# A change to a kernel

A Trainium2 kernel in raw Bass. Each change is traced through the code before it is run; then its result is given, and at the end why.

## The inputs

The reference program's inputs, by name, type and shape:

~~~text
x: float32 [32, 128, 128]
ctx_1024: float32 [32, 128, 128]
mask_BxS2_bf1: bool [32, 128]
mask_BxS_ik0: int32 [32, 128]
L0_xattn_Wq: float32 [128, 128]
L0_xattn_bq: float32 [128]
L0_xattn_Wk: float32 [128, 128]
L0_xattn_bk: float32 [128]
L0_xattn_Wv: float32 [128, 128]
L0_xattn_bv: float32 [128]
L0_xattn_Wo: float32 [128, 128]
L0_xattn_bo: float32 [128]
L0_ffn_w_gate: float32 [128, 8]
L0_ffn_w1: float32 [8, 128, 512]
L0_ffn_w2: float32 [8, 512, 128]
L1_xattn_Wq: float32 [128, 1024]
L1_xattn_Wkv: float32 [128, 2048]
L1_xattn_Wout: float32 [1024, 128]
L1_xattn_bout: float32 [128]
L1_ffn_w1: float32 [128, 512]
L1_ffn_b1: float32 [512]
L1_ffn_w2: float32 [512, 128]
L1_ffn_b2: float32 [128]
~~~

## The kernel

This version passes the check below. Parts that the changes do not touch are left out, as marked.

~~~python
import concourse.bass as bass
from concourse import mybir
from contextlib import ExitStack
FP32 = mybir.dt.float32
FP32R = mybir.dt.float32r
BF16 = mybir.dt.bfloat16
U8 = mybir.dt.uint8
U32 = mybir.dt.uint32
I32 = mybir.dt.int32
ALU = mybir.AluOpType
ACT = mybir.ActivationFunctionType
AXX = mybir.AxisListType.X
NB = 32
P = 128
NH = 16
G = 4
NU = NH // G
DH0 = P // NH
DH1 = 64
INNER = NH * DH1
PAIRS = INNER // P
NE = 8
HC = 4
REPS = 4
TILE = 2 * P
REGION = NB * P + TILE
MAX_TILES = 2 * NB * P // TILE + NE
EPS = 1e-5
FILL0 = 1e8
FILL1 = 1e6
def bf16_parts(value):
    import numpy as np
    parts, rest = [], np.float32(value)
    for _ in range(3):
        bits = np.array([rest], np.float32).view(np.uint32)
        part = ((bits + 0x7FFF + ((bits >> 16) & 1)) & 0xFFFF0000).astype(np.uint32).view(np.float32)[0]
        parts.append(float(part))
        rest = np.float32(rest - part)
    return parts
def over_steps(engine, step, first, last, ahead, behind=2):
    loop_start = (behind + 1) // 2
    loop_end = (NB - 1 - ahead) // 2
    for n in range(first, 2 * loop_start):
        step(n, n % 2)
    with engine.Fori(loop_start, loop_end) as i:
        step(i * 2, 0)
        step(i * 2 + 1, 1)
    for n in range(2 * loop_end, last + 1):
        step(n, n % 2)
def exists(m):
    return not isinstance(m, int) or 0 <= m < NB
def loads(m, p):
    return 8 * (m - p) + 16
def is_first(n):
    return isinstance(n, int) and n == -1
def wait(engine, semaphore, value):
    if isinstance(value, int) and value <= 0:
        return
    engine.wait_ge(semaphore, value)
def build(nc, x, ctx_in, mask_keys, mask_queries, wq0, bq0, wk0, bk0, wv0, bv0, wo0, bo0,
          gate_w, moe_w1, moe_w2, wq1, wkv1, wout1, bout1, ffn_w1, ffn_b1, ffn_w2, ffn_b2, out, c_dram, xs, ys):
    ctx = ExitStack()
    with ctx:
        def sb(name, shape, dt=FP32):
            return ctx.enter_context(nc.sbuf_tensor(name, shape, dt))
        def sem(name):
            return ctx.enter_context(nc.semaphore(name))
        ctx.enter_context(nc.allow_non_contiguous_dma(reason="small bias and weight layouts"))
        bank = [ctx.enter_context(nc.psum_tensor(f"bank{i}", [P, 512], FP32)) for i in range(8)]
        S_BANK, T_BANK = bank[0:2], bank[2:4]
        Y_BANK = (bank[4], bank[5], bank[6], bank[4])
# ... lines 72 to 82 left out
        zero = sb("zero", [P, P])
        X = sb("X", [P, NB, P])
# ... lines 85 to 91 left out
        brow_f = sb("brow_f", [1, 5, 3, P])
        brow_b = sb("brow_b", [1, 4, 3, P], BF16)
        brow = sb("brow", [P, 4, P], BF16)
        mk_bc = sb("mk_bc", [P, NB * P], U8)
        mk3 = sb("mk3", [3, NB * P], U8)
        mk_rows = sb("mk_rows", [P, NB * P], BF16)
# ... lines 98 to 101 left out
        YT = sb("YT", [P, 2, NH, P])
        VZ = YT
        KT1, QT1 = YT[:, :, 0:PAIRS, :], YT[:, :, PAIRS:, :]
        wqk1 = sb("wqk1", [P, 2, INNER])
        wv1 = sb("wv1", [P, INNER])
        wout = sb("wout", [P, PAIRS, P])
        gw = sb("gw", [P, NE])
        w1 = sb("w1", [P, NE, HC * P])
        w2 = sb("w2", [P, NE, HC, P])
        f1 = sb("f1", [P, HC * P])
        f2 = sb("f2", [P, HC, P])
        fb1 = sb("fb1", [P, HC])
# ... lines 114 to 117 left out
        XN = sb("XN", [P, 2, P])
        CX = sb("CX", [P, 2, P])
        XCT = sb("XCT", [P, 2, 2, P])
        QF = sb("QF", [P, 2, NU, P])
        HF = sb("HF", [P, 2, NU, P])
        QS = sb("QS", [P, 2, NU, P], FP32R)
        QC, KC, PARTS = QF[:, 0, 0, :], QF[:, 1, 0, :], HF[:, 0, :, :]
        KBD = sb("KBD", [P, 2, NU, G, P], FP32R)
        wide = sb("wide", [P, 2 * 2 * PAIRS, P])
        XK = wide[:, 0:2, :]
        V1 = wide[:, 0:2 * PAIRS, :].rearrange("p (a k) s -> p a (k s)", a=2).rearrange("p a (h d) -> p a h d", h=NH)
        OT = wide[:, 2 * PAIRS:, :].rearrange("p (a k) s -> p a k s", a=2)
        OT0 = sb("OT0", [P, 2, P])
        RB = sb("RB", [P, P])
# ... lines 132 to 134 left out
        PR = sb("PR", [P, NU, G * P])
        PT = sb("PT", [P, 2, G * P])
        PTC = w1[:, 0:NU, :]
        XND = sb("XND", [P, P])
        XDT = sb("XDT", [P, P])
        H = sb("H", [P, 2, HC, P])
# ... lines 141 to 161 left out
        slot = sb("slot", [P, 2, NB], U32)
        XL, XT, YB = (PR[:, k, 0:TILE].rearrange("p (h s) -> p h s", h=2) for k in range(3))
        gidx = sb("gidx", [P, 2, 2], U32)
        GY = QF[:, 0, :, :].rearrange("p (a i) s -> p a i s", a=2)
        acc = QF[:, 1, 0:2, :]
        ld_bias, ld_mask, ld_w0, ld_w1, ld_ffn = (sem(s) for s in ("ld_bias", "ld_mask", "ld_w0", "ld_w1", "ld_ffn"))
        ld_bqk, ld_gate, ld_x0, ld_x1, ld_x, ld_w2, ld_mq = (
            sem(s) for s in ("ld_bqk", "ld_gate", "ld_x0", "ld_x1", "ld_x", "ld_w2", "ld_mq"))
        const_ready, pool_self, dve_self = (sem(s) for s in ("const_ready", "pool_self", "dve_self"))
        set_pe, set_copy, rows_moved, bd_zeroed = (sem(s) for s in ("set_pe", "set_copy", "rows_moved", "bd_zeroed"))
        rows_zeroed = sem("rows_zeroed")
        c_ready, c_stored = (sem(s) for s in ("c_ready", "c_stored"))
        wq_scaled = sem("wq_scaled")
        parts_ready, out_stored = sem("parts_ready"), [sem("out_stored0"), sem("out_stored1")]
        def wait_apart(engine, *counts):
            counts = [(s, v if isinstance(v, int) else engine.to_reg(v)) for s, v in counts]
            engine.wait_ge(const_ready, 1)
            for s, v in counts:
                wait(engine, s, v)
        def names(prefix, words):
            return {w: sem(f"{prefix}_{w}") for w in words.split()}
# ... lines 183 to 185 left out
        rt = names("rt", "stat var veps rstd xn kept tr xct lg lgc top8 topi tope hot chosen cnt place next picked slots "
                         "placed sc0 sc1 zeroed counts tiles final gap egap")
# ... lines 188 to 191 left out
        x_v = x.rearrange("b s d -> s b d")
        flat_mask = mask_keys.rearrange("b s -> (b s)")
        def norm_dve_stats(dve, s, prev_x, m, p):
            if prev_x is not None:
                wait(dve, prev_x, m + 1)
            nc.vector.bn_stats(stats[:, p, :], X[:, m, :]).then_inc(s["stat"], 1)
            wait_apart(dve, (s["stat"], m + 1), (s["rstd"], m - 1))
            nc.vector.bn_aggr(mv[:, p, :], stats[:, p, :]).then_inc(s["var"], 1)
        def norm_pool(pool, s, m, p):
            p = 2 if s is d or s is rt else p
            wait_apart(pool, (s["var"], m + 1))
            nc.gpsimd.tensor_scalar(veps[:, p, :], mv[:, p, 1:2], EPS, None, ALU.add).then_inc(s["veps"], 1)
            wait(pool, s["veps"], m + 1)
            wait(pool, s["xn"], m if s is d or s is rt else m - 1)
            nc.gpsimd.tensor_tensor(rstd[:, p, :], veps[:, p, :], expo[:], ALU.pow).then_inc(s["rstd"], 1)
        def norm_dve_apply(dve, s, m, p):
            wait(dve, s["rstd"], m + 1)
            wait(dve, s["tr"], m - 1)
            nc.vector.tensor_scalar(XN[:, p, :], X[:, m, :], mv[:, p, 0:1], rstd[:, p, :],
                                    ALU.subtract, ALU.mult).then_inc(s["xn"], 1)
        def norm_alone_stats(dve, s, prev, m):
            wait_apart(dve, (prev, m + 1))
            nc.vector.bn_stats(stats[:, 2, :], X[:, bass.ds(m, 1), :].rearrange("p o d -> p (o d)")).then_inc(s["stat"], 1)
            wait_apart(dve, (s["stat"], m + 1), (s["rstd"], m))
            nc.vector.bn_aggr(mv[:, 2, :], stats[:, 2, :]).then_inc(s["var"], 1)
        def norm_alone_apply(dve, s, m):
            wait(dve, s["rstd"], m + 1)
            wait(dve, s["tr"], m)
            if s is rt:
                wait(dve, s["kept"], m)
            nc.vector.tensor_scalar(XND[:], X[:, bass.ds(m, 1), :].rearrange("p o d -> p (o d)"), mv[:, 2, 0:1],
                                    rstd[:, 2, :], ALU.subtract, ALU.mult).then_inc(s["xn"], 1)
        def load_ctx(sp, s, m, p):
            wait(sp, s["tr"], m - 1)
            sp.dma_start(CX[:, p, :], ctx_in[m]).then_inc(s[f"ctx{p}"], 16)
        def zero_last_tile(engine, e):
            fill = engine.value_load(fill_row[0:1, e:e + 1], min_val=e * REGION, max_val=e * REGION + NB * P)
            engine.dma_start(xs[bass.ds(fill, TILE), :].rearrange("(k p) d -> p k d", p=P),
                             zero[:].unsqueeze(1).broadcast_to([P, 2, P])).then_inc(rt["zeroed"], 16)
        def scale_pool(pool, s, m, p, g):
            wait(pool, s["rd"], NU * m + g + 1)
            unit = PR[:, g, :].rearrange("p (j k) -> p j k", j=G)
            nc.gpsimd.tensor_tensor(unit, unit, rden[:, p, G * g:G * g + G].unsqueeze(2).broadcast_to([P, G, P]),
                                    ALU.mult).then_inc(s["nm"], 1)
        def diagonal(p):
            first = VZ[:, p, :, 0:DH0]
            (row, (step, count), inner) = first.ap
            return bass.AP(first.tensor, first.offset, [row, [step + DH0, count], inner])
        def spread(m_parity, operand):
            base = 2 * 4 * P * m_parity + 4 * P * operand
            return ys[base:base + 4 * P, :]
        def slots(n, p):
            q = 1 - p
            return [((n, p, k), (n - 1, q, k + 2) if k < 2 else (n, p, k - 2), (n - 1, q, k + 1) if k < 3 else (n, p, 0))
                    for k in range(NU)]
        @block.sync
        def _(sp):
            for src, i in ((wq0, 0), (wk0, 1)):
                sp.dma_start(nat0[:, i, :], src).then_inc(ld_w0, 16)
            sp.dma_start(X[:, 0:2, :], x_v[:, 0:2, :]).then_inc(ld_x0, 16)
            def early_loads(n):
                if n == -3:
                    for i, src in enumerate((bq0, bk0)):
                        sp.dma_start(bqk[:, i:i + 1], src.unsqueeze(1)).then_inc(ld_bqk, 16)
                    sp.dma_start(mk_bc[:, 0:4 * P], flat_mask[0:4 * P].partition_broadcast(P)).then_inc(ld_mask, 16)
                    sp.dma_start(mk3[:], flat_mask.partition_broadcast(3)).then_inc(ld_mask, 16)
                    for src, i in ((wv0, 2), (wo0, 3)):
                        sp.dma_start(nat0[:, i, :], src).then_inc(ld_w2, 16)
                    sp.dma_start(gw[:], gate_w).then_inc(ld_gate, 16)
                if n == -2:
                    sp.wait_ge(const_ready, 1)
                    sp.wait_ge(rows_zeroed, 1)
                    sp.wait_ge(parts_ready, 1)
                    for r in range(3):
                        sp.dma_start(brow[r:r + 1, :, :], brow_b[0:1, :, r, :]).then_inc(rows_moved, 16)
                if n == -1:
                    sp.dma_start(X[:, 8:20, :], x_v[:, 8:20, :]).then_inc(ld_x, 16)
                    sp.dma_start(mk_bc[:, 4 * P:], flat_mask[4 * P:].partition_broadcast(P)).then_inc(ld_x, 16)
                if n == 0:
                    sp.dma_start(X[:, 20:, :], x_v[:, 20:, :]).then_inc(ld_x, 16)
                    sp.dma_start(mq_i[:], mask_queries).then_inc(ld_mq, 16)
                if n == 1:
                    sp.dma_start(w1[:], moe_w1.rearrange("e d h -> d e h")).then_inc(ld_ffn, 16)
                if n == 2:
                    sp.dma_start(w2[:], moe_w2.rearrange("e (c p) d -> p e c d", p=P)).then_inc(ld_ffn, 16)
                if n == 3:
                    for t, src in ((wqk1[:, 0, :], wq1), (wqk1[:, 1, :], wkv1[:, 0:INNER]), (wv1[:], wkv1[:, INNER:]),
                                   (wout[:], wout1.rearrange("(c p) d -> p c d", p=P))):
                        sp.dma_start(t, src).then_inc(ld_w1, 16)
                    sp.dma_start(f1[:], ffn_w1).then_inc(ld_ffn, 16)
                    sp.dma_start(f2[:], ffn_w2.rearrange("(c p) d -> p c d", p=P)).then_inc(ld_ffn, 16)
                    sp.dma_start(fb1[:], ffn_b1.rearrange("(c p) -> p c", p=P)).then_inc(ld_ffn, 16)
                    sp.dma_start(ys[2 * NB * P:, :].rearrange("(k p) d -> p k d", p=P),
                                 zero[:].unsqueeze(1).broadcast_to([P, 2 * NE, P])).then_inc(rt["zeroed"], 16)
            def step0(n, p):
                if exists(n + 1):
                    m = n + 1
                    if isinstance(n, int) and m < 2:
                        sp.wait_ge(bd_zeroed, m + 1)
                    wait_apart(sp, (a["kw"], 16 * (m + 1)), (a["s"], NU * (m - 1)))
                    for j in range(G):
                        rows = spread(1 - p, 1).rearrange("(g j x) s -> j x g s", g=NU, j=G)[j]
                        sp.dma_start(KBD[32 * j:32 * j + 32, 1 - p, :, j, :].bitcast(FP32), rows).then_inc(a["bd"], 16)
                    wait_apart(sp, (a["qw"], 32 * (m + 1)))
                    sp.dma_start(QS[:, 1 - p, :, :].bitcast(FP32),
                                 spread(1 - p, 0).rearrange("(g x) s -> x g s", g=NU)).then_inc(a["qs"], 16)
                if exists(n + 3):
                    load_ctx(sp, a, n + 3, 1 - p)
                if isinstance(n, int):
                    early_loads(n)
                if exists(n + 2):
                    m = n + 2
                    wait_apart(sp, (a["kl"], m + 1), (a["bd"], 16 * G * (m - 1)))
                    sp.dma_start(spread(p, 1).rearrange("(c o i) s -> c o i s", o=2, i=2),
                                 PARTS[:, 0:2, :].unsqueeze(1).broadcast_to([P, 2, 2, P])).then_inc(a["kw"], 16)
                    wait_apart(sp, (a["ql"], m + 1), (a["qs"], 16 * (m - 1)))
                    for o in range(2):
                        sp.dma_start(spread(p, 0).rearrange("(c o i) s -> o c i s", o=2, i=2)[o],
                                     PARTS[:, 2 + o, :].unsqueeze(1).broadcast_to([P, 2, P])).then_inc(a["qw"], 16)
            over_steps(sp, step0, -3, NB, 3, 4)
            sp.wait_ge(c_ready, 1)
            sp.dma_start(c_dram, mq_b[:]).then_inc(c_stored, 16)
            sp.wait_ge(c_stored, 16)
            sp.wait_ge(rows_zeroed, 5)
            sp.wait_ge(rows_zeroed, 3)
            sp.wait_ge(rt["counts"], 1)
            for e in range(NE // 2):
# ... lines 319 to 322 left out
            sp.wait_ge(rt["sc1"], NB * 16)
            sp.wait_ge(rt["zeroed"], (NE + 1) * 16)
            for e in range(NE):
                shift = sp.value_load(row_shift[0:1, e:e + 1], min_val=0, max_val=e * REGION)
# ... lines 327 to 334 left out
            def step1(n, p):
                if exists(n + 2):
                    load_ctx(sp, c, n + 2, p)
                if exists(n + 1):
                    wait(sp, c["s"], NU * n)
                    for half in range(2):
                        sp.dma_start(c_rows[DH1 * half:DH1 * half + 3, 1 - p, :], c_dram[n + 1]).then_inc(c[f"mask{1 - p}"], 16)
                if exists(n - 2):
                    wait(sp, d["x"], n - 1)
                    sp.dma_start(out[n - 2], acc[:, p, :]).then_inc(out_stored[p], 16)
# ... lines 345 to 348 left out
        def _(pool):
            nc.gpsimd.memset(ident[:], 0.0).then_inc(pool_self, 1)
            nc.gpsimd.memset(patt[0:1, 3:], 0.0)
            for k in range(3):
# ... lines 353 to 355 left out
            pool.wait_ge(pool_self, 1)
            nc.gpsimd.affine_select(out=ident[:], in_=ident[:], compare_op=ALU.not_equal, fill=1.0, base=0,
                                    pattern=[[-1, P]], channel_multiplier=1).then_inc(const_ready, 1)
            nc.gpsimd.memset(ones3[:], 1.0)
            nc.gpsimd.memset(brow[:], 0.0).then_inc(rows_zeroed, 1)
            flat_kbd = KBD[:].rearrange("p a g j s -> p a (g j s)").bitcast(FP32)
            nc.gpsimd.memset(mk_rows[:].bitcast(FP32), 0.0).then_inc(rows_zeroed, 1)
            nc.gpsimd.memset(flat_kbd[:, 0, :], 0.0).then_inc(bd_zeroed, 1)
            nc.gpsimd.memset(flat_kbd[:, 1, :], 0.0).then_inc(bd_zeroed, 1)
            def late_constants(n):
                if n == -2:
                    nc.gpsimd.memset(zero[:], 0.0).then_inc(rows_zeroed, 1)
                    nc.gpsimd.iota(iota_e[:], [[1, NE]], base=0, channel_multiplier=0, allow_small_or_imprecise_dtypes=True)
                    nc.gpsimd.iota(iota_t[:], [[TILE, NB - 1]], base=TILE, channel_multiplier=0, allow_small_or_imprecise_dtypes=True)
                    nc.gpsimd.memset(onesb[:], 1.0)
                    nc.gpsimd.memset(upper[:], 1.0).then_inc(pool_self, 1)
                    nc.gpsimd.iota(next_row[:], [[REGION, NE]], base=0, channel_multiplier=0, allow_small_or_imprecise_dtypes=True)
                    nc.gpsimd.iota(region[:], [[REGION, NE]], base=0, channel_multiplier=0, allow_small_or_imprecise_dtypes=True)
                    pool.wait_ge(pool_self, 2)
                    nc.gpsimd.affine_select(out=upper[:], in_=upper[:], compare_op=ALU.is_gt, fill=0.0, base=0,
                                            pattern=[[1, P]], channel_multiplier=-1).then_inc(rows_zeroed, 1)
                if n == 1:
                    nc.gpsimd.memset(ones_row[:], 1.0)
                    nc.gpsimd.memset(c_rows[:], 0.0).then_inc(rows_zeroed, 1)
            def step0(n, p):
                if exists(n - 1):
                    wait_apart(pool, (a["rd"], n), (a["rt"], n - 1))
                    nc.gpsimd.tensor_copy(RB[:].rearrange("p (h d) -> p h d", h=NH),
                                          rden[:, 1 - p, :].unsqueeze(2).broadcast_to([P, NH, DH0])).then_inc(a["rb"], 1)
                if exists(n - 2):
                    norm_pool(pool, rt, n - 2, p)
                if exists(n + 3):
                    norm_pool(pool, a, n + 3, 1 - p)
                if isinstance(n, int):
                    late_constants(n)
                for k in (1, 2):
                    if exists(n - 4):
                        wait_apart(pool, (rt["placed"], n - 3), (rt["kept"], n - 3))
                        nc.gpsimd.indirect_dma_start(xs, bass.IndirectOffsetOnAxis(scat_idx[:, p, k - 1:k], 0), XK[:, p, :],
                                                     None).then_inc(rt[f"sc{p}"], 16)
                if exists(n - 2):
                    wait_apart(pool, (rt["xn"], n - 1), *([(rt[f"sc{p}"], 2 * loads(n - 4, p))] if exists(n - 4) else []))
                    nc.gpsimd.tensor_copy(XK[:, p, :], XND[:]).then_inc(rt["kept"], 1)
# ... lines 399 to 428 left out
        def _(act):
# ... lines 430 to 432 left out
            def read_xct(s, m, p, both, free_sem, free_count):
                M_BANK = M2_BANK if s is a else bank[7]
                act.wait_ge(s["tr"], m + 1)
                wait(act, free_sem, free_count)
                k = 2 if both else 1
                nc.scalar.activation(XCT[:, p, 0:k, :], M_BANK[:, 0:k * P].rearrange("p (k s) -> p k s", k=k),
                                     ACT.Copy).then_inc(s["xct"], 1)
            def exponentials(s, m, p, g):
                wait_apart(act, (s["mx"], NU * m + g + 1), (s["t"], NU * (m - 1) + g + 1))
                for j in range(G):
                    h = G * g + j
                    last = nc.scalar.activation(PR[:, g, j * P:(j + 1) * P], S_BANK[g % 2][:, j * P:(j + 1) * P], ACT.Exp,
                                                bias=nmx[:, p, h:h + 1], accum_out=den[:, p, h:h + 1])
                last.then_inc(s["e"], 1)
            def read_PT(s, m, g):
                act.wait_ge(s["t"], NU * m + g + 1)
                wait(act, s["pv"], NU * (m - 1) + g + 1 if s is c else NU * m + g - 1)
                nc.scalar.activation(PTC[:, g, :] if s is c else PT[:, g % 2, :], T_BANK[g % 2][:], ACT.Copy).then_inc(s["pt1"], 1)
            def step0(n, p):
                q, m, l = 1 - p, n + 1, n + 2
                if exists(l):
                    read_xct(a, l, p, True, a["v0"], l - 1)
                if exists(n):
                    exponentials(a, n, p, 0)
                if exists(l):
                    act.wait_ge(a["qc"], l + 1)
                    wait(act, a["qw"], 32 * l)
                    nc.scalar.activation(PARTS[:, 2, :].bitcast(FP32R), QC, ACT.Copy).then_inc(a["qh"], 1)
                if exists(n - 1):
                    read_PT(a, n - 1, 3)
                if exists(n):
                    exponentials(a, n, p, 1)
                if exists(n - 1):
                    act.wait_ge(a["pv"], NU * n)
                    wait(act, a["o"], n - 2)
                    nc.scalar.activation(OT0[:, q, :], bank[6][:, 0:P], ACT.Copy).then_inc(a["oT"], 1)
                if exists(n):
                    exponentials(a, n, p, 2)
                if exists(n):
                    read_PT(a, n, 1)
                    exponentials(a, n, p, 3)
                if exists(m):
                    act.wait_ge(a["v0"], m + 1)
                    wait(act, a["pv"], NU * (m - 1))
                    nc.scalar.activation(diagonal(q), bank[4][:, 2 * P:3 * P].rearrange("p (h d) -> p h d", h=NH),
                                         ACT.Copy).then_inc(a["vc"], 1)
# ... lines 479 to 496 left out
                def read_v(half):
                    act.wait_ge(c["v"], 2 * m + half + 1)
                    wait(act, c["pv"], NU * (m - 1))
                    nc.scalar.activation(V1[:, q, 8 * half:8 * half + 8, :], bank[5 + half][:].rearrange("p (h d) -> p h d", h=8),
                                         ACT.Copy).then_inc(c["vc"], 1)
                def read_heads(half):
                    act.wait_ge(c["pv"], NU * (n - 1) + 2 * half + 2)
                    wait(act, c["o"], n - 2)
                    nc.scalar.activation(OT[:, q, 4 * half:4 * half + 4, :].rearrange("p c s -> p (c s)"), bank[5 + half][:],
                                         ACT.Copy).then_inc(c["oT"], 1)
# ... lines 507 to 528 left out
        def _(dve):
            chain = [0]
            def link(ins):
                chain[0] += 1
                ins.then_inc(dve_self, 1)
                dve.wait_ge(dve_self, chain[0])
            link(nc.vector.memset(VZ[:], 0.0))
            def weights_and_masks(n):
                if n == -3:
                    dve.wait_ge(ld_bias, 64)
                    link(nc.vector.tensor_copy(brow_b[:, :, 0, :], brow_f[:, 0:4, 0, :]))
                    link(nc.vector.tensor_tensor(brow_f[:, 0:4, 1, :], brow_f[:, 0:4, 0, :], brow_b[:, :, 0, :], ALU.subtract))
                    link(nc.vector.tensor_copy(brow_b[:, :, 1, :], brow_f[:, 0:4, 1, :]))
                    nc.vector.tensor_tensor(brow_b[:, :, 2, :], brow_f[:, 0:4, 1, :], brow_b[:, :, 1, :],
                                            ALU.subtract).then_inc(parts_ready, 1)
                    dve.wait_ge(ld_x0, 16)
                if n == -2:
                    dve.wait_ge(set_pe, 1)
                    nc.vector.tensor_copy(wqkT[:].rearrange("p i c -> p (i c)"), bank[1][:, 0:2 * P]).then_inc(set_copy, 1)
                    dve.wait_ge(ld_bqk, 32)
                    dve.wait_ge(ld_mask, 32)
                    link(nc.vector.tensor_scalar(bqk[:, 0:1], bqk[:, 0:1], float(DH0) ** -0.5, None, ALU.mult))
                if n == -1:
                    dve.wait_ge(set_pe, 2)
                    nc.vector.tensor_copy(wv0T[:], bank[2][:, 0:P])
                    nc.vector.tensor_copy(wo0T[:], bank[2][:, P:2 * P])
                    link(nc.vector.tensor_copy(pcol[:], bank[2][:, 2 * P:2 * P + 1]))
                    dve.wait_ge(rows_zeroed, 2)
                    nc.vector.tensor_scalar(mk_rows[0:3, 0:4 * P], mk3[:, 0:4 * P], -1.0, pcol[0:3, 0:1],
                                            ALU.add, ALU.mult).then_inc(set_copy, 1)
                    dve.wait_ge(ld_x1, 16)
                if n == 1:
                    nc.vector.tensor_scalar(mk_rows[0:3, 4 * P:], mk3[:, 4 * P:], -1.0, pcol[0:3, 0:1],
                                            ALU.add, ALU.mult).then_inc(set_copy, 1)
                if n == 2:
                    dve.wait_ge(ld_x, 48)
                    dve.wait_ge(rows_zeroed, 4)
                if n == 3:
                    dve.wait_ge(ld_mq, 16)
                    link(nc.vector.tensor_scalar(mq_f[:, 0, :], mq_i[:], -1.0, 1.0, ALU.mult, ALU.add))
                    link(nc.vector.tensor_scalar(mq_f[:, 1, :], mq_f[:, 0, :], -FILL1, None, ALU.mult))
                    link(nc.vector.tensor_copy(mq_b[:, 0, :], mq_f[:, 1, :]))
                    link(nc.vector.tensor_tensor(mq_f[:, 2, :], mq_f[:, 1, :], mq_b[:, 0, :], ALU.subtract))
                    link(nc.vector.tensor_copy(mq_b[:, 1, :], mq_f[:, 2, :]))
                    nc.vector.tensor_tensor(mq_b[:, 2, :], mq_f[:, 2, :], mq_b[:, 1, :], ALU.subtract).then_inc(c_ready, 1)
            def row_max(s, m, p, g):
                dve.wait_ge(s["s"], NU * m + g + 1)
                nc.vector.tensor_reduce(nmx[:, p, G * g:G * g + G], S_BANK[g % 2][:].rearrange("p (j k) -> p j k", j=G),
                                        AXX, ALU.max, negate=True).then_inc(s["mx"], 1)
            def sums_reciprocal(s, m, p, g):
                dve.wait_ge(s["e"], NU * m + g + 1)
                nc.vector.reciprocal(rden[:, p, G * g:G * g + G], den[:, p, G * g:G * g + G]).then_inc(s["rd"], 1)
            def read_PT(s, m, g):
                dve.wait_ge(s["t"], NU * m + g + 1)
                wait(dve, s["pv"], NU * (m - 1) + g + 1 if s is c else NU * m + g - 1)
                nc.vector.tensor_copy(PTC[:, g, :] if s is c else PT[:, g % 2, :], T_BANK[g % 2][:]).then_inc(s["pt0"], 1)
            def step0(n, p):
                q, l = 1 - p, n + 2
# ... lines 587 to 600 left out
                    nc.vector.tensor_tensor(picked[:], hot1[:], place[:].unsqueeze(1).broadcast_to([P, 2, NE]),
                                            ALU.mult).then_inc(rt["picked"], 1)
                if exists(n - 2):
                    norm_alone_stats(dve, rt, a["x"], n - 2)
                if exists(n + 3):
                    norm_dve_stats(dve, a, None, n + 3, q)
                if exists(l):
                    dve.wait_ge(a["kq"], l + 1)
                    nc.vector.scalar_tensor_tensor(KC, bank[4][:, 0:P], bqk[:, 1:2], mk_bc[:, bass.ds(l * P, P)],
                                                   ALU.add, ALU.mult).then_inc(a["kc"], 1)
                    wait(dve, a["qh"], l)
                    nc.vector.tensor_scalar(QC, bank[4][:, P:2 * P], float(DH0) ** -0.5, bqk[:, 0:1],
                                            ALU.mult, ALU.add).then_inc(a["qc"], 1)
                if exists(n):
                    row_max(a, n, p, 1)
                if exists(l):
# ... lines 617 to 619 left out
                    dve.wait_ge(a["kh"], l + 1)
                    nc.vector.tensor_tensor(PARTS[:, 1, :].bitcast(FP32R), KC, PARTS[:, 0, :], ALU.subtract).then_inc(a["kl"], 1)
                    dve.wait_ge(a["qh"], l + 1)
                    wait(dve, a["qw"], 32 * l)
                    nc.vector.tensor_tensor(PARTS[:, 3, :].bitcast(FP32R), QC, PARTS[:, 2, :], ALU.subtract).then_inc(a["ql"], 1)
                if exists(n):
                    row_max(a, n, p, 2)
# ... lines 627 to 645 left out
                if exists(n - 3):
                    wait_apart(dve, (rt["topi"], n - 2))
                    nc.vector.tensor_copy(tope[:, :, bass.ds(n - 3, 1)], topi[:, 0:2].unsqueeze(2)).then_inc(rt["tope"], 1)
                if exists(n - 3):
                    wait(dve, rt["tope"], n - 2)
                    nc.vector.tensor_tensor(hot1[:], iota_e[:].unsqueeze(1).broadcast_to([P, 2, NE]),
                                            tope[:, :, bass.ds(n - 3, 1)].broadcast_to([P, 2, NE]), ALU.is_equal).then_inc(rt["hot"], 1)
                if exists(n):
                    read_PT(a, n, 0)
# ... lines 655 to 668 left out
                if exists(n + 3):
                    norm_dve_apply(dve, a, n + 3, q)
                if exists(n - 1):
                    dve.wait_ge(a["o"], n)
                    xrow = X[:, bass.ds(n - 1, 1), :].rearrange("p o d -> p (o d)")
                    nc.vector.tensor_tensor(xrow, M2_BANK[:, 0:P], xrow, ALU.add).then_inc(a["x"], 1)
            over_steps(dve, step0, -3, NB + 3, 3, 4)
            dve.wait_ge(rt["slots"], NB)
            dve.wait_ge(rt["next"], NB)
            dve.wait_ge(a["x"], NB)
            e_axis = iota_e[:].unsqueeze(1).broadcast_to([P, NB, NE])
            nc.vector.tensor_copy(fill_row[:], next_row[:]).then_inc(rt["counts"], 1)
            nc.vector.tensor_tensor(gap[:], topv[:, 1, :], topv[:, 0, :], ALU.subtract).then_inc(rt["gap"], 1)
            link(nc.vector.tensor_tensor(place[:], next_row[:], region[:], ALU.subtract))
            span = route[3].rearrange("p n e -> p e n")[:, :, 0:NB - 1]
# ... lines 684 to 721 left out
                def read_y(g):
                    dve.wait_ge(c["y"], NU * m + g + 1)
                    wait(dve, c["s"], NU * (m - 1))
                    nc.vector.tensor_copy(YT[:, q, G * g:G * g + G, :].rearrange("p h s -> p (h s)"),
                                          Y_BANK[g][:]).then_inc(c["yc"], 1)
                def add_experts(i, done):
                    xrow = X[:, bass.ds(n + 2, 1), :].rearrange("p o d -> p (o d)")
                    nc.vector.scalar_tensor_tensor(xrow, GY[:, p, i, :], gate[:, i, bass.ds(n + 2, 1)], xrow,
                                                   ALU.mult, ALU.add).then_inc(mix[done], 1)
# ... lines 731 to 790 left out
        def _(pe):
# ... lines 792 to 797 left out
            def late_weights(n):
                if n == -2:
                    pe.wait_ge(set_copy, 1)
                if n == -1:
                    pe.wait_ge(ld_w2, 32)
                    for i in range(2):
                        nc.tensor.transpose(bank[2][:, i * P:(i + 1) * P], nat0[:, 2 + i, :], ident[:])
                    mm(bank[2][:, 2 * P:2 * P + 1], patt[:], one1[:], start=True, stop=True).then_inc(set_pe, 1)
                if n == 3:
                    pe.wait_ge(ld_gate, 16)
                    pe.wait_ge(set_copy, 3)
                    pe.wait_ge(rows_zeroed, 4)
            def transpose_in(s, m, p, both, m_free, m_count):
                M_BANK = M2_BANK if s is a else bank[7]
                pe.wait_ge(s["xn"], m + 1)
                if both:
                    pe.wait_ge(s[f"ctx{p}"], loads(m, p))
                wait(pe, m_free, m_count)
                last = nc.tensor.transpose(M_BANK[:, 0:P], XN[:, p, :], ident[:])
                if both:
                    last = nc.tensor.transpose(M_BANK[:, P:2 * P], CX[:, p, :], ident[:])
                last.then_inc(s["tr"], 1)
            def transpose_unit(s, m, g):
                wait(pe, s["e"] if s is a else s["nm"], NU * m + g + 1)
                wait(pe, s[f"pt{g % 2}"], 2 * m + g // 2)
                for j in range(G):
                    last = nc.tensor.transpose(T_BANK[g % 2][:, j * P:(j + 1) * P], PR[:, g, j * P:(j + 1) * P], ident[:])
                last.then_inc(s["t"], 1)
            def step0(n, p):
# ... lines 827 to 829 left out
                def scores(m, p, g):
                    waits = [(a["e"], NU * m + g - 1)]
                    if g == 0:
                        waits += [(a["qs"], 16 * (m + 1)), (a["bd"], 16 * G * (m + 1))]
                    wait_apart(pe, *waits)
                    mm(S_BANK[g % 2][:].rearrange("p (j k) -> p j k", j=G), ones3[:],
                       mk_rows[:, bass.ds(m * P, P)].unsqueeze(1).broadcast_to([P, G, P]), start=True, stop=False,
                       skip_group_check=True)
                    mm(S_BANK[g % 2][:], QS[:, p, g, :], KBD[:, p, g, :, :].rearrange("p j s -> p (j s)"),
                       start=False, stop=True, skip_group_check=True).then_inc(a["s"], 1)
                def values(m, p, g):
                    wait(pe, a[f"pt{g % 2}"], 2 * m + g // 2 + 1)
                    if g == 0:
                        pe.wait_ge(a["vc"], m + 1)
                        wait(pe, a["oT"], m)
                    for j in range(G):
                        h = G * g + j
                        last = mm(bank[6][:, 0:P], VZ[:, p, h, :], PT[:, g % 2, j * P:(j + 1) * P],
                                  start=(h == 0), stop=(h == NH - 1))
                    last.then_inc(a["pv"], 1)
                def project():
                    pe.wait_ge(a["xct"], l + 1)
                    wait(pe, a["vc"], n + 1)
                    mm(bank[4][:, 0:P], wqkT[:, 1, :], XCT[:, p, 1, :], start=True, stop=True)
                    mm(bank[4][:, P:2 * P], wqkT[:, 0, :], XCT[:, p, 0, :], start=True, stop=True).then_inc(a["kq"], 1)
                for k, (scored, turned, used) in enumerate(slots(n, p)):
# ... lines 856 to 882 left out
                        nc.tensor.transpose(M2_BANK[:, 2 * P:3 * P], RB[:], ident[:]).then_inc(a["rt"], 1)
                    if k == 3 and exists(m):
                        if isinstance(n, int) and n == -1:
                            pe.wait_ge(set_copy, 2)
                            pe.wait_ge(rows_moved, 48)
                        pe.wait_ge(a["qc"], min(l + 1, NB) if isinstance(n, int) else l + 1)
                        mm(bank[4][:, 2 * P:3 * P], XCT[:, q, 1, :], wv0T[:], start=True, stop=False)
                        mm(bank[4][:, 2 * P:3 * P], ones3[:], brow[:, 0, :], start=False, stop=True).then_inc(a["v0"], 1)
                    if k == 0 and exists(l):
                        project()
                    if k == 3 and exists(n - 1):
                        wait(pe, a["oN"], n)
                        if exists(l):
                            pe.wait_ge(a["xct"], l + 1)
                        else:
                            wait(pe, a["x"], n - 1)
                        mm(M2_BANK[:, 0:P], OT0[:, q, :], wo0T[:], start=True, stop=False)
                        mm(M2_BANK[:, 0:P], ones3[:], brow[:, 1, :], start=False, stop=True).then_inc(a["o"], 1)
            over_steps(pe, step0, -3, NB + 3, 3, 4)
            pe.wait_ge(ld_ffn, 80)
            def transpose_tile(t):
                pe.wait_ge(b["xl"], t * 16 + 16)
                for k in range(2):
                    last = nc.tensor.transpose(bank[2][:, k * P:(k + 1) * P], XL[:, k, :], ident[:])
                last.then_inc(b["tr"], 1)
            pe.wait_ge(rt["tiles"], 1)
            starts = [pe.value_load(tile_start[0:1, e:e + 1], min_val=0, max_val=MAX_TILES) for e in range(NE + 1)]
            transpose_tile(0)
            for e in range(NE):
                with pe.Fori(starts[e], starts[e + 1]) as t:
                    pe.wait_ge(b["xt"], t + 1)
                    for k in range(2):
                        pe.wait_ge(b[f"hr{k}"], t)
                        for i in range(HC):
                            last = mm(bank[k][:, i * P:(i + 1) * P], w1[:, e, i * P:(i + 1) * P], XT[:, k, :], start=True, stop=True)
                        last.then_inc(b[f"h{k}"], 1)
                    transpose_tile(t + 1)
                    for k in range(2):
                        pe.wait_ge(b[f"hr{k}"], t + 1)
                        pe.wait_ge(b[f"yc{k}"], t)
                        for i in range(HC):
                            last = mm(bank[4 + k][:, 0:P], H[:, k, i, :], w2[:, e, i, :], start=(i == 0), stop=(i == HC - 1))
                        last.then_inc(b[f"y{k}"], 1)
            total = starts[NE]
            pe.wait_ge(wq_scaled, 1)
            pe.wait_ge(rows_zeroed, 5)
            def step1(n, p):
                q, m = 1 - p, n + 1
                def project_v(half):
                    if exists(n - 1):
                        wait(pe, c["oT"], 2 * (n - 1) + half + 1)
                    else:
                        pe.wait_ge(c["yc"], NU * m + half + 2)
                    mm(bank[5 + half][:], XCT[:, q, 1, :], wv1[:, 512 * half:512 * half + 512], start=True, stop=True).then_inc(c["v"], 1)
# ... lines 937 to 1038 left out
_INS = ["x", "ctx_1024", "mask_BxS2_bf1", "mask_BxS_ik0", "L0_xattn_Wq", "L0_xattn_bq", "L0_xattn_Wk", "L0_xattn_bk",
        "L0_xattn_Wv", "L0_xattn_bv", "L0_xattn_Wo", "L0_xattn_bo", "L0_ffn_w_gate", "L0_ffn_w1", "L0_ffn_w2",
        "L1_xattn_Wq", "L1_xattn_Wkv", "L1_xattn_Wout", "L1_xattn_bout", "L1_ffn_w1", "L1_ffn_b1", "L1_ffn_w2", "L1_ffn_b2"]
def kernel(**inputs):
# ... lines 1043 to 1047 left out
    for name in _INS:
        a = _np.ascontiguousarray(inputs[name])
        arrays[f"in_{name}_dram"] = a
        args.append(nc.dram_tensor(f"in_{name}_dram", a.shape, mybir.dt.from_np(a.dtype), kind="ExternalInput").ap())
    args.append(nc.dram_tensor("out_0_dram", (NB, P, P), FP32, kind="ExternalOutput").ap())
    args.append(nc.dram_tensor("query_mask_parts", (NB, 3, P), BF16, kind="Internal").ap())
    for name, rows in (("expert_inputs", NE * REGION), ("expert_outputs", MAX_TILES * TILE)):
        args.append(nc.dram_tensor(name, (rows, P), FP32, kind="Internal").ap())
# ... lines 1056 to 1059 left out
~~~

## The check

Each version is built for the chip and then run in the instruction-level simulator with its race detector on. The run must end, and the outputs must be finite and agree with the reference within bounds. A version can fail by a data race, a semaphore race, a deadlock, NaN or inf, wrong values, a read of memory that it has not written, or a refusal by the build. The simulator fills memory that was never written with NaN and refuses most reads of bytes that still belong to an earlier tile.

## Change 1, to the kernel above

~~~diff
--- before.py
+++ after.py
@@ -37,14 +37,20 @@
         parts.append(float(part))
         rest = np.float32(rest - part)
     return parts
-def over_steps(engine, step, first, last, ahead, behind=2):
+def over_steps(engine, step, first, last, ahead, behind=2, between=None):
     loop_start = (behind + 1) // 2
     loop_end = (NB - 1 - ahead) // 2
     for n in range(first, 2 * loop_start):
         step(n, n % 2)
-    with engine.Fori(loop_start, loop_end) as i:
-        step(i * 2, 0)
-        step(i * 2 + 1, 1)
+    cuts = list(range(loop_start, loop_end, 3)) + [loop_end] if between else [loop_start, loop_end]
+    for k, (low, high) in enumerate(zip(cuts, cuts[1:])):
+        if between:
+            between(k)
+        with engine.Fori(low, high) as i:
+            step(i * 2, 0)
+            step(i * 2 + 1, 1)
+    if between:
+        between(len(cuts) - 1)
     for n in range(2 * loop_end, last + 1):
         step(n, n % 2)
 def exists(m):
@@ -165,8 +171,8 @@
         GY = QF[:, 0, :, :].rearrange("p (a i) s -> p a i s", a=2)
         acc = QF[:, 1, 0:2, :]
         ld_bias, ld_mask, ld_w0, ld_w1, ld_ffn = (sem(s) for s in ("ld_bias", "ld_mask", "ld_w0", "ld_w1", "ld_ffn"))
-        ld_bqk, ld_gate, ld_x0, ld_x1, ld_x, ld_w2, ld_mq = (
-            sem(s) for s in ("ld_bqk", "ld_gate", "ld_x0", "ld_x1", "ld_x", "ld_w2", "ld_mq"))
+        ld_bqk, ld_gate, ld_x0, ld_x1, ld_x2, ld_x3, ld_mk, ld_w2, ld_mq = (
+            sem(s) for s in ("ld_bqk", "ld_gate", "ld_x0", "ld_x1", "ld_x2", "ld_x3", "ld_mk", "ld_w2", "ld_mq"))
         const_ready, pool_self, dve_self = (sem(s) for s in ("const_ready", "pool_self", "dve_self"))
         set_pe, set_copy, rows_moved, bd_zeroed = (sem(s) for s in ("set_pe", "set_copy", "rows_moved", "bd_zeroed"))
         rows_zeroed = sem("rows_zeroed")
@@ -246,9 +252,9 @@
                     for k in range(NU)]
         @block.sync
         def _(sp):
+            sp.dma_start(X[:, 0:2, :], x_v[:, 0:2, :]).then_inc(ld_x0, 16)
             for src, i in ((wq0, 0), (wk0, 1)):
                 sp.dma_start(nat0[:, i, :], src).then_inc(ld_w0, 16)
-            sp.dma_start(X[:, 0:2, :], x_v[:, 0:2, :]).then_inc(ld_x0, 16)
             def early_loads(n):
                 if n == -3:
                     for i, src in enumerate((bq0, bk0)):
@@ -258,31 +264,40 @@
                     for src, i in ((wv0, 2), (wo0, 3)):
                         sp.dma_start(nat0[:, i, :], src).then_inc(ld_w2, 16)
                     sp.dma_start(gw[:], gate_w).then_inc(ld_gate, 16)
-                if n == -2:
-                    sp.wait_ge(const_ready, 1)
-                    sp.wait_ge(rows_zeroed, 1)
-                    sp.wait_ge(parts_ready, 1)
-                    for r in range(3):
-                        sp.dma_start(brow[r:r + 1, :, :], brow_b[0:1, :, r, :]).then_inc(rows_moved, 16)
                 if n == -1:
-                    sp.dma_start(X[:, 8:20, :], x_v[:, 8:20, :]).then_inc(ld_x, 16)
-                    sp.dma_start(mk_bc[:, 4 * P:], flat_mask[4 * P:].partition_broadcast(P)).then_inc(ld_x, 16)
+                    sp.dma_start(mk_bc[:, 4 * P:12 * P], flat_mask[4 * P:12 * P].partition_broadcast(P)).then_inc(ld_mk, 16)
                 if n == 0:
-                    sp.dma_start(X[:, 20:, :], x_v[:, 20:, :]).then_inc(ld_x, 16)
+                    sp.dma_start(X[:, 8:14, :], x_v[:, 8:14, :]).then_inc(ld_x2, 16)
+                if n == 1:
+                    sp.dma_start(X[:, 14:20, :], x_v[:, 14:20, :]).then_inc(ld_x2, 16)
+                if n == 2:
+                    sp.dma_start(mk_bc[:, 12 * P:], flat_mask[12 * P:].partition_broadcast(P)).then_inc(ld_x3, 16)
                     sp.dma_start(mq_i[:], mask_queries).then_inc(ld_mq, 16)
-                if n == 1:
-                    sp.dma_start(w1[:], moe_w1.rearrange("e d h -> d e h")).then_inc(ld_ffn, 16)
-                if n == 2:
-                    sp.dma_start(w2[:], moe_w2.rearrange("e (c p) d -> p e c d", p=P)).then_inc(ld_ffn, 16)
                 if n == 3:
-                    for t, src in ((wqk1[:, 0, :], wq1), (wqk1[:, 1, :], wkv1[:, 0:INNER]), (wv1[:], wkv1[:, INNER:]),
-                                   (wout[:], wout1.rearrange("(c p) d -> p c d", p=P))):
-                        sp.dma_start(t, src).then_inc(ld_w1, 16)
+                    sp.dma_start(X[:, 20:26, :], x_v[:, 20:26, :]).then_inc(ld_x3, 16)
+            def late_loads(k):
+                if k == 0:
+                    sp.dma_start(X[:, 26:, :], x_v[:, 26:, :]).then_inc(ld_x3, 16)
+                if k in (0, 2):
+                    half = 4 * (k // 2)
+                    sp.dma_start(w1[:, half:half + 4, :], moe_w1[half:half + 4].rearrange("e d h -> d e h")).then_inc(ld_ffn, 16)
+                if k in (1, 3):
+                    half = 4 * (k // 2)
+                    sp.dma_start(w2[:, half:half + 4, :, :],
+                                 moe_w2[half:half + 4].rearrange("e (c p) d -> p e c d", p=P)).then_inc(ld_ffn, 16)
+                if k == 1:
+                    sp.dma_start(ys[2 * NB * P:, :].rearrange("(k p) d -> p k d", p=P),
+                                 zero[:].unsqueeze(1).broadcast_to([P, 2 * NE, P])).then_inc(rt["zeroed"], 16)
+                    sp.dma_start(fb1[:], ffn_b1.rearrange("(c p) -> p c", p=P)).then_inc(ld_ffn, 16)
+                if k == 2:
                     sp.dma_start(f1[:], ffn_w1).then_inc(ld_ffn, 16)
                     sp.dma_start(f2[:], ffn_w2.rearrange("(c p) d -> p c d", p=P)).then_inc(ld_ffn, 16)
-                    sp.dma_start(fb1[:], ffn_b1.rearrange("(c p) -> p c", p=P)).then_inc(ld_ffn, 16)
-                    sp.dma_start(ys[2 * NB * P:, :].rearrange("(k p) d -> p k d", p=P),
-                                 zero[:].unsqueeze(1).broadcast_to([P, 2 * NE, P])).then_inc(rt["zeroed"], 16)
+                if k == 3:
+                    for t, src in ((wqk1[:, 0, :], wq1), (wqk1[:, 1, :], wkv1[:, 0:INNER])):
+                        sp.dma_start(t, src).then_inc(ld_w1, 16)
+                if k == 4:
+                    for t, src in ((wv1[:], wkv1[:, INNER:]), (wout[:], wout1.rearrange("(c p) d -> p c d", p=P))):
+                        sp.dma_start(t, src).then_inc(ld_w1, 16)
             def step0(n, p):
                 if exists(n + 1):
                     m = n + 1
@@ -308,7 +323,12 @@
                     for o in range(2):
                         sp.dma_start(spread(p, 0).rearrange("(c o i) s -> o c i s", o=2, i=2)[o],
                                      PARTS[:, 2 + o, :].unsqueeze(1).broadcast_to([P, 2, P])).then_inc(a["qw"], 16)
-            over_steps(sp, step0, -3, NB, 3, 4)
+                if isinstance(n, int) and n == -2:
+                    sp.wait_ge(rows_zeroed, 1)
+                    sp.wait_ge(parts_ready, 1)
+                    for r in range(3):
+                        sp.dma_start(brow[r:r + 1, :, :], brow_b[0:1, :, r, :]).then_inc(rows_moved, 16)
+            over_steps(sp, step0, -3, NB, 3, 4, late_loads)
             sp.wait_ge(c_ready, 1)
             sp.dma_start(c_dram, mq_b[:]).then_inc(c_stored, 16)
             sp.wait_ge(c_stored, 16)
@@ -359,11 +379,12 @@
             nc.gpsimd.memset(ones3[:], 1.0)
             nc.gpsimd.memset(brow[:], 0.0).then_inc(rows_zeroed, 1)
             flat_kbd = KBD[:].rearrange("p a g j s -> p a (g j s)").bitcast(FP32)
-            nc.gpsimd.memset(mk_rows[:].bitcast(FP32), 0.0).then_inc(rows_zeroed, 1)
             nc.gpsimd.memset(flat_kbd[:, 0, :], 0.0).then_inc(bd_zeroed, 1)
-            nc.gpsimd.memset(flat_kbd[:, 1, :], 0.0).then_inc(bd_zeroed, 1)
             def late_constants(n):
+                if n == -3:
+                    nc.gpsimd.memset(mk_rows[:].bitcast(FP32), 0.0).then_inc(rows_zeroed, 1)
                 if n == -2:
+                    nc.gpsimd.memset(flat_kbd[:, 1, :], 0.0).then_inc(bd_zeroed, 1)
                     nc.gpsimd.memset(zero[:], 0.0).then_inc(rows_zeroed, 1)
                     nc.gpsimd.iota(iota_e[:], [[1, NE]], base=0, channel_multiplier=0, allow_small_or_imprecise_dtypes=True)
                     nc.gpsimd.iota(iota_t[:], [[TILE, NB - 1]], base=TILE, channel_multiplier=0, allow_small_or_imprecise_dtypes=True)
@@ -532,15 +553,19 @@
                 chain[0] += 1
                 ins.then_inc(dve_self, 1)
                 dve.wait_ge(dve_self, chain[0])
-            link(nc.vector.memset(VZ[:], 0.0))
+            nc.vector.memset(VZ[:, 0], 0.0)
+            def bias_rows():
+                dve.wait_ge(ld_bias, 64)
+                link(nc.vector.tensor_copy(brow_b[:, :, 0, :], brow_f[:, 0:4, 0, :]))
+                link(nc.vector.tensor_tensor(brow_f[:, 0:4, 1, :], brow_f[:, 0:4, 0, :], brow_b[:, :, 0, :], ALU.subtract))
+                link(nc.vector.tensor_copy(brow_b[:, :, 1, :], brow_f[:, 0:4, 1, :]))
+                nc.vector.tensor_tensor(brow_b[:, :, 2, :], brow_f[:, 0:4, 1, :], brow_b[:, :, 1, :],
+                                        ALU.subtract).then_inc(parts_ready, 1)
+            def late_inputs(k):
+                if k == 1:
+                    dve.wait_ge(ld_x3, 48)
             def weights_and_masks(n):
                 if n == -3:
-                    dve.wait_ge(ld_bias, 64)
-                    link(nc.vector.tensor_copy(brow_b[:, :, 0, :], brow_f[:, 0:4, 0, :]))
-                    link(nc.vector.tensor_tensor(brow_f[:, 0:4, 1, :], brow_f[:, 0:4, 0, :], brow_b[:, :, 0, :], ALU.subtract))
-                    link(nc.vector.tensor_copy(brow_b[:, :, 1, :], brow_f[:, 0:4, 1, :]))
-                    nc.vector.tensor_tensor(brow_b[:, :, 2, :], brow_f[:, 0:4, 1, :], brow_b[:, :, 1, :],
-                                            ALU.subtract).then_inc(parts_ready, 1)
                     dve.wait_ge(ld_x0, 16)
                 if n == -2:
                     dve.wait_ge(set_pe, 1)
@@ -557,13 +582,16 @@
                     nc.vector.tensor_scalar(mk_rows[0:3, 0:4 * P], mk3[:, 0:4 * P], -1.0, pcol[0:3, 0:1],
                                             ALU.add, ALU.mult).then_inc(set_copy, 1)
                     dve.wait_ge(ld_x1, 16)
+                if n == 0:
+                    link(nc.vector.memset(VZ[:, 1], 0.0))
                 if n == 1:
                     nc.vector.tensor_scalar(mk_rows[0:3, 4 * P:], mk3[:, 4 * P:], -1.0, pcol[0:3, 0:1],
                                             ALU.add, ALU.mult).then_inc(set_copy, 1)
                 if n == 2:
-                    dve.wait_ge(ld_x, 48)
+                    dve.wait_ge(ld_mk, 16)
                     dve.wait_ge(rows_zeroed, 4)
                 if n == 3:
+                    dve.wait_ge(ld_x2, 32)
                     dve.wait_ge(ld_mq, 16)
                     link(nc.vector.tensor_scalar(mq_f[:, 0, :], mq_i[:], -1.0, 1.0, ALU.mult, ALU.add))
                     link(nc.vector.tensor_scalar(mq_f[:, 1, :], mq_f[:, 0, :], -FILL1, None, ALU.mult))
@@ -604,6 +632,8 @@
                     norm_alone_stats(dve, rt, a["x"], n - 2)
                 if exists(n + 3):
                     norm_dve_stats(dve, a, None, n + 3, q)
+                if isinstance(n, int) and n == -2:
+                    bias_rows()
                 if exists(l):
                     dve.wait_ge(a["kq"], l + 1)
                     nc.vector.scalar_tensor_tensor(KC, bank[4][:, 0:P], bqk[:, 1:2], mk_bc[:, bass.ds(l * P, P)],
@@ -672,7 +702,7 @@
                     dve.wait_ge(a["o"], n)
                     xrow = X[:, bass.ds(n - 1, 1), :].rearrange("p o d -> p (o d)")
                     nc.vector.tensor_tensor(xrow, M2_BANK[:, 0:P], xrow, ALU.add).then_inc(a["x"], 1)
-            over_steps(dve, step0, -3, NB + 3, 3, 4)
+            over_steps(dve, step0, -3, NB + 3, 3, 4, late_inputs)
             dve.wait_ge(rt["slots"], NB)
             dve.wait_ge(rt["next"], NB)
             dve.wait_ge(a["x"], NB)
@@ -899,7 +929,7 @@
                         mm(M2_BANK[:, 0:P], OT0[:, q, :], wo0T[:], start=True, stop=False)
                         mm(M2_BANK[:, 0:P], ones3[:], brow[:, 1, :], start=False, stop=True).then_inc(a["o"], 1)
             over_steps(pe, step0, -3, NB + 3, 3, 4)
-            pe.wait_ge(ld_ffn, 80)
+            pe.wait_ge(ld_ffn, 112)
             def transpose_tile(t):
                 pe.wait_ge(b["xl"], t * 16 + 16)
                 for k in range(2):
~~~

### Trace

1. The diff in order.
- `over_steps` gains `between` and cuts the Fori range into pieces.
- Semaphore `ld_x` becomes `ld_x2`, `ld_x3` and `ld_mk`.
- SP issues X[0:2] first. The brow moves leave `early_loads` for the end of SP step -2.
- X 8:14, 14:20, 20:26 and 26: and mk_bc 4P:12P and 12P: become separate loads.
- w1, w2, f1, f2, fb1, layer 1 weights and the ys zero fill move to `late_loads(k)`.
- Pool: the mk_rows memset moves to n=-3, the KBD half 1 memset to n=-2.
- DVE: VZ[:,0] is cleared unlinked at the start, VZ[:,1] at n=0. `bias_rows` moves to n=-2. The waits are new, including `late_inputs`.
- PE: `ld_ffn` 80 becomes 112.

2. Loop cuts. With `ahead=3, behind=4`, `loop_start` is 2 and `loop_end` is (32-1-3)//2 = 14. `list(range(2, 14, 3)) + [14]` is [2,5,8,11,14], giving loops with n=4..9, 10..15, 16..21 and 22..27. `between` runs for k=0..3 before each and for k=4 after the last. The epilogue starts at n=28. No step is skipped or repeated, and engines without `between` keep their one loop, `[loop_start, loop_end]`. Every `late_loads` branch 0..4 is reached exactly once.

3. Are X tiles landed before DVE reads them? `norm_dve_stats(dve, a, None, n + 3, q)` reads tile n+3. Tiles 0 and 1 follow `ld_x0` at n=-3; tiles 2 to 7 follow `ld_x1` at n=-1, where tile 2 is read (that load is in lines left out and unchanged). Tile 8 is read at n=5. `dve.wait_ge(ld_x2, 32)` stands at n=3, and exactly two DMAs raise `ld_x2`. The first loop reaches n=9, tile 12, inside 8:20. `late_inputs(1)` waits `ld_x3` at 48 before n=10, tile 13, while tile 20 comes at n=17. Three DMAs raise `ld_x3`: mk_bc at n=2, 20:26 at n=3, 26: at k=0. Only the full total is waited for, so partial counts from concurrent DMAs cannot satisfy it.

4. Is mk_bc ready? KC reads block l=n+2. Blocks 0..3 come under `ld_mask`. Block 4 is read at n=2 after `dve.wait_ge(ld_mk, 16)`, whose load spans blocks 4..11. Block 11 is read at n=9 and block 12 at n=10, just past the `ld_x3` wait. The boundary fits exactly. In loop 0 the DMA writes columns from 12P while DVE reads at most block 11, so the addresses are disjoint.

5. Can DVE and SP wait on each other? SP step n ends on `a["kl"]` n+3, which DVE produces in step n. DVE step 3 waits `ld_x2` (issued at SP n=0 and n=1) and `ld_mq` (SP n=2). Both are issued in `early_loads`, ahead of the `kl` wait of their own step. DVE before n=10 needs SP's k=0 block, which follows SP step 3, and that needs only DVE step 3. There is no cycle.

6. The brow chain. DVE at n=-2 runs `bias_rows()` before the `kq` wait, with RAW steps linked and the last raising `parts_ready`. SP at the end of step -2 waits `kl` 1, then `rows_zeroed` 1 and `parts_ready` 1, then issues three DMAs. The removed `const_ready` wait is still made inside `wait_apart` for m=0. PE at n=-1 waits `rows_moved` 48 before using brow. SP's `kl` 1 depends on PE project at n=-2, which precedes that PE wait. The loads raising `ld_bias` are in lines left out; nothing printed ties them to the moved code.

7. Pool counts. `rows_zeroed` was brow, mk_rows, zero, upper, c_rows; the order is the same, so 1, 2, 4 and 5 mean what they meant. DVE's `rows_zeroed` 2 before writing `mk_rows[0:3, ...]` follows the memset at Pool n=-3, which needs only var 1 from DVE n=-3.
`bd_zeroed`: half 0 gives 1 and half 1 gives 2 at Pool n=-2. SP at n=-1 (p=1) writes KBD half 0 after waiting 1; at n=0 (p=0) it writes half 1 after waiting 2. Pool n=-2 needs var 2, which DVE makes at n=-2 before `bias_rows`. It closes.

8. Is VZ[:,1] cleared before ACT fills its diagonal? ACT writes `diagonal(q)` with m=n+1: n=-1 gives half 0, n=0 gives half 1. At n=0 ACT waits `a["v0"]` 2. PE raises that after `pe.wait_ge(a["qc"], 3)`. DVE raises `qc` 3 in its step 0 for l=2. `weights_and_masks` must run before the stats line, since at n=-3 it holds `ld_x0`; its call lies in lines left out, but the printed parts after the stats do not contain it before KC. The linked memset at n=0 therefore precedes `qc` 3, and so ACT's write. PE first reads half 1 in values for m=1, after `vc` 2.

9. Does the unlinked VZ[:,0] memset reach ACT in order? DVE is strict FIFO by the Trainium skill's queue description, but its VectorE page warns that an immediate same-engine read after write is stale. The next DVE instruction here is bn_stats on X, which touches no VZ. ACT's write at m=0 waits v0, behind `qc` 1, many linked DVE instructions later. `bias_rows` alone waits on `dve_self` after several instructions.

10. Late weights. `ld_ffn` is raised by w1 twice, w2 twice, fb1, f1, f2: seven DMAs, 112, and PE waits 112. `ld_w1` still totals 64. Slices half=0 and half=4 cover NE=8, with shapes [P,4,512] and [P,4,4,128] on both sides. Other waits on `ld_ffn` or `ld_w1` would be in lines left out. PTC aliases w1 only in layer 1, after the expert loop.

11. The ys fill reads `zero`. It runs at k=1, before n=10. `zero` is count 3; DVE waited 4 at n=2 and SP passed `kl` made after it. Rows from 8192 to 10240 number 2048 = 2*NE*P, apart from the `spread` rows below 16*P. `rt["zeroed"]` still ends at (NE+1)*16.

12. mq_i is loaded at SP n=2 and read at DVE n=3 after `ld_mq` 16. The X-before-nat0 swap changes no count. There is a net gain of two semaphores.

13. Weighing. No printed line yields a race, a cycle or an unwritten read. The riskiest new access is the VZ[:,1] memset at n=0 against ACT's diagonal write, closed by `pe.wait_ge(a["qc"], ...)` in front of `v0`. The next is mk_bc block 12 at n=10, closed by `dve.wait_ge(ld_x3, 48)`. The residual risk is an unseen wait with an old `ld_ffn` count. The forecast is a pass.

Verdict before the run: it passes the check (chance of passing: 85 in 100).

### Result

The version passed the check. It also gave the right result on a Trainium2 chip.

## Why change 1 passed

A near version failed with a data race:

~~~text
RaceCondition: Single-core race (core 0)
READ(w2) without proper synchronization with prior op WRITE(w2) that updates ld_ffn to 112, but this READ only waited on ld_ffn >= 96.
Prior Instruction I-448 :  SP DMACopy out=[dt.float32@w2_set+2048:[[4096, 128], [128, 16], [1, 128]]] in=[dt.float32@in_L0_ffn_w2_dram_set+262144:[[512, 32], [16384, 16], [1, 512]]] queue=qSPDynamicHW mode=Copy oob_is_err=True cce_op=AluOpType.bypass single_packet=False dst_dge_shape=(262144, 4, 512, 16, 1048576, 32, 0, 1) ant_dge_precooked=False  update:S[ld_ffn]+=16
[cut]
~~~

From that version to this one:

~~~diff
--- before.py
+++ after.py
@@ -930,5 +930,5 @@
                         mm(M2_BANK[:, 0:P], ones3[:], brow[:, 1, :], start=False, stop=True).then_inc(a["o"], 1)
             over_steps(pe, step0, -3, NB + 3, 3, 4)
-            pe.wait_ge(ld_ffn, 80)
+            pe.wait_ge(ld_ffn, 112)
             def transpose_tile(t):
                 pe.wait_ge(b["xl"], t * 16 + 16)
~~~

The sum that could most easily have broken is `ld_ffn`. The old code raised it by five loads (w1, w2, f1, f2, fb1), 5 × 16 = 80. `late_loads` splits w1 and w2 in two, making seven loads, 7 × 16 = 112. In issue order they reach 16 (w1), 32 (w2), 48 (fb1), 64 (w1), 80 (f1), 96 (f2) and 112 (second half of w2, k=3). `pe.wait_ge(ld_ffn, 112)` covers them all before `mm(bank[4 + k][:, 0:P], H[:, k, i, :], w2[:, e, i, :], ...)`.

The near version differs only in keeping 80. Its message names I-448 writing `w2_set+2048`, and 4 experts × 4 × 128 = 2048, so it is the half for experts 4 to 7, the increment that ends at 112. The reader is not printed; likely it is that PE matmul. The message says the read waited for 96, while the printed wait is 80; nothing printed accounts for 96.

The rule is in the message (the read needs proper synchronization with the write that updates `ld_ffn` to 112) and in the Trainium skill's DMA page: completion is not FIFO, and only the full count says all data landed.

The trace in hindsight. Step 10 decided it: seven DMAs, 112, against PE's 112.
Steps 5 and 9 are false in detail. Step 5: "that needs only DVE step 3"; SP step 3 also waits for `a["s"]` at 12 and, in `load_ctx`, `a["tr"]` at 5. Nor does an SP step end on `a["kl"]`: the wait for `a["ql"]` at n+3, also raised by DVE in step n, comes after it. Step 9: "behind `qc` 1"; at n=-1, l is 1 and PE waits for `qc` 2, which only strengthens the order.
Step 8 rests on where `weights_and_masks` is called, which is left out. Steps 6 and 10 rest on unseen `ld_bias` loads and unseen `ld_ffn` or `ld_w1` waits; the pass settles these for the simulator. The chip gave the right result, which proves no ordering.

To carry over. When a change splits or adds DMAs that raise a shared semaphore, recount every increment and check that each wait meant to cover them all takes the full new total, not the old constant.
